# A change to a kernel

A Trainium2 kernel in raw Bass. Each change is traced through the code before it is run; then its result is given, and at the end why.

## The inputs

The reference program's inputs, by name, type and shape:

~~~text
x: float32 [64, 32, 512]
cond_128: float32 [64, 128]
fside_S_0: float32 [32]
L0_cond_W0: float32 [128, 128]
L0_cond_b0: float32 [128]
L0_cond_W1: float32 [128, 128]
L0_cond_b1: float32 [128]
L0_cond_W2: float32 [128, 8]
L0_cond_b2: float32 [8]
L0_cond_weight: float32 [8, 32, 32, 1]
L0_cond_bias_k: float32 [8, 32]
L0_ffn_W_org: float32 [512, 512]
L0_ffn_lora_down: float32 [8, 512, 64]
L0_ffn_lora_up: float32 [8, 64, 512]
L0_ffn_lora_keys: float32 [8, 128]
L0_ffn_Wq: float32 [128, 512]
L1_cond_weight: float32 [32, 8, 9]
L1_cond_c_weight: float32 [32, 128]
L1_ffn_up: float32 [16, 32, 128]
L1_ffn_down: float32 [16, 128, 32]
L1_ffn_perm: int32 [512]
~~~

## The kernel

This version passes the check below.

~~~python
from contextlib import ExitStack
import numpy as np
import concourse.bass as bass
from concourse import mybir
ALU = mybir.AluOpType
ACT = mybir.ActivationFunctionType
AX = mybir.AxisListType
F32 = mybir.dt.float32
F32R = mybir.dt.float32r
I32 = mybir.dt.int32
P = 128
B, C, L = 64, 32, 512
E, R, KD = 8, 64, 128
NK = 8
H, DH, MH = 16, 32, 128
TAPS, CG = 9, 8
PH = 4
M = L // PH
BG = P // C
NG = 2
NCH = B // (BG * NG)
TN = P * NG
CB = BG * NG
BANK = 512
TPB = BANK // TN
NL = (E * R // P) // TPB
HPB = BANK // TN
NB = H // HPB
HT = H * DH // P
HPT = P // DH
GR = 8
KR = GR // HPB
EARLY = 3
SCORE_SCALE = 1.0 / (C * float(KD) ** 0.5)
assert NCH % 2 == 0 and NG == 2 and NL == 2
TAPB = 3
PACK_A = dict(condT=B, W0=P, W1=P, W2=NK, b0=1, b1=1, cwT=C, side=C, b2=NK, ident=P)
PACK_B = dict(keysT=E, Wq=L, W3=TAPB * P, dn=H * DH)
def offsets(pack):
    at, out = 0, {}
    for name, n in pack.items():
        out[name] = (at, at + n)
        at += n
    return out, at
def adaln_ffn(nc, x, pack_a, pack_b, wK, Wt, down, up, upf, idx, out):
    col_a, width_a = offsets(PACK_A)
    col_b, width_b = offsets(PACK_B)
    ctx = ExitStack()
    with ctx:
        def sb(name, shape, dt=F32):
            return ctx.enter_context(nc.sbuf_tensor(name, shape, dt))
        def sem(name):
            return ctx.enter_context(nc.semaphore(name))
        def bank(name):
            return ctx.enter_context(nc.psum_tensor(name, [P, BANK], F32))
        ps_a = [bank("ps_a0"), bank("ps_a1")]
        ps_b = [bank("ps_b0"), bank("ps_b1")]
        ps_up = [bank("ps_up0"), bank("ps_up1")]
        ps_dn = bank("ps_dn")
        ps_c = bank("ps_c")
        pa = sb("pa", [P, width_a])
        pb = sb("pb", [P, width_b])
        def A(name):
            return pa[:, col_a[name][0]:col_a[name][1]]
        def Bp(name):
            return pb[:, col_b[name][0]:col_b[name][1]]
        wK_sb = sb("wK_sb", [NK, C * C + C])
        warm = sb("warm", [P, 2])
        stage_w = sb("stage_w", [P, 4, PH * L])
        Wt_h, Wt_l = sb("Wt_h", [P, PH, L], F32R), sb("Wt_l", [P, PH, L], F32R)
        dw_h, dw_l = sb("dw_h", [P, PH, L], F32R), sb("dw_l", [P, PH, L], F32R)
        up_h, up_l = sb("up_h", [P, PH, L], F32R), sb("up_l", [P, PH, L], F32R)
        upf_s = sb("upf_s", [P, H, MH], F32R)
        mixer = sb("mixer", [P, B // BG, P])
        mix_bias = sb("mix_bias", [P, B * C])
        conv_bias = sb("conv_bias", [P, B * C])
        kern = sb("kern", [B, C * C])
        kern_b, ctx_b = sb("kern_b", [B, C]), sb("ctx_b", [B, C])
        route = sb("route", [P, PH, E])
        h1, h2 = sb("h1", [P, B]), sb("h2", [P, B])
        lg, att = sb("lg", [B, NK]), sb("att", [B, NK])
        attT = sb("attT", [NK, B])
        stat = sb("stat", [B, 4])
        index = sb("index", [P, H + HT], I32)
        ig = index[:, 0:H]
        isc = index[:, H:H + HT]
        xs = sb("xs", [P, NG, L])
        xr = sb("xr", [P, NG, L])
        yf = sb("yf", [P, 2, L])
        y_h, y_l = sb("y_h", [P, PH, TN], F32R), sb("y_l", [P, PH, TN], F32R)
        ysum = sb("ysum", [P, PH, CB])
        sc_st = sb("sc_st", [CB, 4])
        coef_e = sb("coef_e", [CB, E])
        coef = sb("coef", [CB, E])
        coef_b = sb("coef_b", [CB, E, R])
        coefT = sb("coefT", [P, PH, CB])
        hf = sb("hf", [P, 2, TPB, TN])
        h_h, h_l = sb("h_h", [P, PH, TN], F32R), sb("h_l", [P, PH, TN], F32R)
        x1 = sb("x1", [P, NG, L])
        x1p = sb("x1p", [P, CB, M + 2])
        zf = sb("zf", [P, 2, BANK])
        z_h, z_l = sb("z_h", [P, PH, TN], F32R), sb("z_l", [P, PH, TN], F32R)
        x1T = sb("x1T", [P, PH, TN])
        gat = sb("gat", [P, GR, TN], F32R)
        act = sb("act", [P, KR, BANK])
        oT = sb("oT", [P, 2, TN])
        ztab = [nc.dram_tensor(f"ztab{n}", (2 * L, TN), F32, kind="Internal").ap() for n in range(2)]
        kern_tab = nc.dram_tensor("kern_tab", (B, C * C), F32, kind="Internal").ap()
        kern_b_tab = nc.dram_tensor("kern_b_tab", (1, B * C), F32, kind="Internal").ap()
        ctx_b_tab = nc.dram_tensor("ctx_b_tab", (1, B * C), F32, kind="Internal").ap()
        s_pa, s_pb, s_wk, s_idx = sem("pack_a_in"), sem("pack_b_in"), sem("kernels_in"), sem("index_in")
        s_wd, s_ww, s_wu, s_wf = sem("down_in"), sem("worg_in"), sem("up_in"), sem("heads_up_in")
        s_one = sem("warm_set")
        s_mz = sem("mixer_zeroed")
        s_pz = sem("pads_zeroed")
        s_cp = sem("cond_product")
        s_cg = sem("cond_gelu")
        s_dv = sem("vector_setup")
        s_ce = sem("cond_exp")
        s_kp = sem("kernel_products")
        s_kc, s_cc_b = sem("kernels_copied"), sem("context_added")
        s_kt, s_bt, s_ct_b = sem("kernels_stored"), sem("mix_bias_stored"), sem("conv_bias_stored")
        s_mx = sem("mixers_in")
        s_mb = [sem("mix_bias_in_first"), sem("mix_bias_in")]
        s_cb = sem("conv_bias_in")
        s_rp, s_rt = sem("route_product"), sem("route_set")
        s_hw, s_lw = sem("weights_high"), sem("weights_low")
        s_x = [sem(f"x_in{g}") for g in range(NG)]
        s_xc = sem("x_kept")
        s_mix, s_yf, s_yh, s_yl, s_ys = sem("mixed"), sem("y_full"), sem("y_high"), sem("y_low"), sem("y_summed")
        s_yu = sem("y_multiplied")
        s_sc, s_sm, s_se, s_sr = sem("scores"), sem("scores_max"), sem("scores_exp"), sem("scores_recip")
        s_cf, s_ct, s_cc = sem("coef_ready"), sem("coef_turned"), sem("coefT_copied")
        s_lo, s_hf, s_hh, s_hl = sem("lora_down"), sem("h_full"), sem("h_high"), sem("h_low")
        s_bu, s_x1 = sem("base_and_up"), sem("x1_ready")
        s_xp = [sem(f"x1_phases{g}") for g in range(NG)]
        s_cv, s_zf, s_zh, s_zl = sem("convolved"), sem("z_full"), sem("z_high"), sem("z_low")
        s_xt, s_xe = sem("x1_turned"), sem("x1T_copied")
        s_xo = [sem(f"x1T_out{g}") for g in range(NG)]
        s_zt = [sem(f"z_table{g}") for g in range(NG)]
        s_g = [sem(f"gathered{s}") for s in range(GR)]
        s_up, s_ga, s_dn, s_oe = sem("heads_up"), sem("activated"), sem("heads_down"), sem("oT_copied")
        s_so = [sem(f"scattered{s}") for s in range(2)]
        s_ix = sem("index_stepped")
        def before(eng, s, value):
            if not isinstance(value, int) or value > 0:
                eng.wait_ge(s, value)
        def there(j):
            return not isinstance(j, int) or 0 <= j < NCH
        block = ctx.enter_context(nc.Block())
        @block.sync
        def _(sp):
            def load_x(i, g):
                before(sp, s_mix, NG * (i - 1) + g + 1)
                before(sp, s_xc, NG * (i - 1) + g + 1)
                sp.dma_start(xs[:, g, :], x[bass.ds((i * NG + g) * P, P), :]).then_inc(s_x[g], 16)
            def phases(i, g):
                sp.wait_ge(s_x1, NG * i + g + 1)
                before(sp, s_xt, NG * (i - 1) + g + 1)
                for b in range(BG):
                    sp.dma_start(x1p[:, BG * g + b, 1:1 + M],
                                 x1[C * b:C * b + C, g, :].rearrange("c (r m) -> c r m", r=PH)).then_inc(s_xp[g], 16)
            def store_z(j, g, odd):
                if g == 0:
                    for s in range(GR):
                        before(sp, s_g[s], 16 * (H // GR) * (j - 1))
                cols = slice(P * g, P * g + P)
                sp.wait_ge(s_zh, NG * j + g + 1)
                sp.dma_start(ztab[odd][0:L, cols].rearrange("(m r) t -> m r t", r=PH),
                             z_h[:, :, cols].bitcast(F32)).then_inc(s_zt[g], 16)
                sp.wait_ge(s_zl, NG * j + g + 1)
                sp.dma_start(ztab[odd][L:2 * L, cols].rearrange("(m r) t -> m r t", r=PH),
                             z_l[:, :, cols].bitcast(F32)).then_inc(s_zt[g], 16)
                sp.wait_ge(s_xe, NG * j + g + 1)
                sp.dma_start(out[:, bass.ds(j * TN + P * g, P)].rearrange("(m r) t -> m r t", r=PH),
                             x1T[:, :, cols]).then_inc(s_xo[g], 16)
            def chunk(i, odd, more=True):
                for g in range(NG):
                    if there(i - 1):
                        store_z(i - 1, g, 1 - odd)
                    if more:
                        load_x(i + 1, g)
                for g in range(NG):
                    phases(i, g)
            sp.dma_start(pa[:, :], pack_a).then_inc(s_pa, 16)
            sp.dma_start(wK_sb[:, :], wK).then_inc(s_wk, 16)
            sp.dma_start(index[:, :], idx).then_inc(s_idx, 16)
            for g in range(NG):
                load_x(0, g)
            sp.dma_start(stage_w[:, 0, :], down).then_inc(s_wd, 16)
            sp.dma_start(pb[:, :], pack_b).then_inc(s_pb, 16)
            sp.dma_start(stage_w[:, 1, :], Wt).then_inc(s_ww, 16)
            sp.wait_ge(s_kc, 3)
            sp.dma_start(kern_tab[:, :], kern[:, :]).then_inc(s_kt, 16)
            sp.dma_start(kern_b_tab.rearrange("a (b o) -> (a b) o", b=B), kern_b[:, :]).then_inc(s_bt, 16)
            sp.wait_ge(s_mz, 1)
            sp.wait_ge(s_kt, 16)
            for q in range(BG):
                sp.dma_start(mixer[C * q:C * q + C, :, C * q:C * q + C],
                             kern_tab.rearrange("(g q) (i o) -> q i g o", q=BG, i=C)[q]).then_inc(s_mx, 16)
            sp.wait_ge(s_bt, 16)
            for s, cols in zip(s_mb, (slice(0, TN), slice(TN, B * C))):
                sp.dma_start(mix_bias[:, cols], kern_b_tab[:, cols].broadcast_to([P, cols.stop - cols.start])
                             ).then_inc(s, 16)
            sp.dma_start(stage_w[:, 2, :], up).then_inc(s_wu, 16)
            for q in range(HPT):
                sp.dma_start(stage_w[DH * q:DH * q + DH, 3, :], upf).then_inc(s_wf, 16)
            sp.wait_ge(s_cc_b, 1)
            sp.dma_start(ctx_b_tab.rearrange("a (b o) -> (a b) o", b=B), ctx_b[:, :]).then_inc(s_ct_b, 16)
            sp.wait_ge(s_ct_b, 16)
            sp.dma_start(conv_bias[:, :], ctx_b_tab.broadcast_to([P, B * C])).then_inc(s_cb, 16)
            sp.wait_ge(s_pz, 1)
            for i in range(3):
                chunk(i, i % 2)
            with sp.Fori(3, NCH - 2, 2) as i:
                chunk(i, 1)
                chunk(i + 1, 0)
            chunk(NCH - 1, 1, more=False)
            for g in range(NG):
                store_z(NCH - 1, g, 1)
            for g in range(NG):
                sp.wait_ge(s_xo[g], 16 * NCH)
            for s in range(2):
                sp.wait_ge(s_so[s], 16 * (HT // 2) * NCH)
        @block.gpsimd
        def _(pool):
            limit = pool.alloc_register("limit")
            def value(v):
                if isinstance(v, int):
                    return v
                pool.reg_mov(limit, v)
                return limit
            def gather(j, h, odd):
                free = value(NB * j + (h - GR) // HPB + 1 if h >= GR else NB * (j - 1) + (h + H - GR) // HPB + 1)
                pool.wait_ge(s_ix, 3)
                before(pool, s_up, free)
                pool.indirect_dma_start(
                    out=gat[:, h % GR, :].bitcast(F32), out_offset=None, in_=ztab[odd],
                    in_offset=bass.IndirectOffsetOnAxis(ap=ig[:, h:h + 1], axis=0),
                ).then_inc(s_g[h % GR], 16)
            def scatter(j, t):
                ready = value(HT * j + t + 1)
                pool.wait_ge(s_ix, 3)
                pool.wait_ge(s_oe, ready)
                pool.indirect_dma_start(
                    out=out.rearrange("l (c t) -> (l c) t", t=TN),
                    out_offset=bass.IndirectOffsetOnAxis(ap=isc[:, t:t + 1], axis=0),
                    in_=oT[:, t % 2, :], in_offset=None, compute_op=ALU.add,
                ).then_inc(s_so[t % 2], 16)
            def chunk(j, odd):
                for g in range(NG):
                    pool.wait_ge(s_zt[g], 32 * (j + 1))
                for h in range(GR):
                    gather(j, h, odd)
                if not isinstance(j, int) or j > 0:
                    scatter(j - 1, HT - 1)
                for h in range(GR, GR + HPT):
                    gather(j, h, odd)
                if not isinstance(j, int) or j > 0:
                    done = value(16 * (HT // 2) * j)
                    pool.wait_ge(s_ix, 3)
                    for s in range(2):
                        pool.wait_ge(s_so[s], done)
                    pool.tensor_scalar(isc[:, :], isc[:, :], 1.0, None, ALU.add).then_inc(s_ix, 1)
                    pool.wait_ge(s_ix, j + 3)
                for g in range(NG):
                    pool.wait_ge(s_xo[g], 16 * (j + 1))
                scatter(j, 0)
                for h in range(GR + HPT, H):
                    gather(j, h, odd)
                for t in range(1, HT - 1):
                    scatter(j, t)
            pool.memset(mixer[:, :, :], 0.0).then_inc(s_mz, 1)
            pool.memset(x1p[:, :, :], 0.0).then_inc(s_pz, 1)
            pool.wait_ge(s_idx, 16)
            pool.wait_ge(s_mz, 1)
            pool.wait_ge(s_pz, 1)
            for n, q in enumerate((1, 3)):
                rows = slice(DH * q, DH * q + DH)
                pool.tensor_scalar(ig[rows, :], ig[rows, :], float(L), None, ALU.add).then_inc(s_ix, 1)
                pool.wait_ge(s_ix, n + 1)
            pool.tensor_scalar(isc[:, :], isc[:, :], float(NCH), None, ALU.mult).then_inc(s_ix, 1)
            pool.wait_ge(s_ix, 3)
            chunk(0, 0)
            with pool.Fori(1, NCH - 1, 2) as j:
                chunk(j, 1)
                chunk(j + 1, 0)
            chunk(NCH - 1, 1)
            scatter(NCH - 1, HT - 1)
        @block.scalar
        def _(sc):
            def high(dst, src, s, value):
                sc.wait_ge(s, value)
                sc.copy(dst, src).then_inc(s_hw, 1)
            def y_high(i, g):
                if g == 0:
                    before(sc, s_bu, NG * (i - 1) + 1)
                else:
                    before(sc, s_yu, i)
                sc.wait_ge(s_yf, NG * i + g + 1)
                sc.copy(y_h[:, :, P * g:P * g + P],
                        yf[:, g, :].rearrange("p (r t) -> p r t", r=PH)).then_inc(s_yh, 1)
            def scores_exp(i):
                sc.wait_ge(s_sm, 2 * (i + 1))
                sc.activation(coef_e[:, :], ps_c[0:CB, 0:E], ACT.Exp, bias=sc_st[:, 1:2],
                              scale=SCORE_SCALE, accum_out=sc_st[:, 2:3]).then_inc(s_se, 1)
            def z_high(j, g):
                before(sc, s_zt[g], 32 * j)
                sc.wait_ge(s_zf, NG * j + g + 1)
                sc.copy(z_h[:, :, P * g:P * g + P].rearrange("p r (b o) -> p r b o", b=BG),
                        zf[:, g, :].rearrange("p (b r o) -> p r b o", b=BG, r=PH)).then_inc(s_zh, 1)
                before(sc, s_xo[g], 16 * j)
                sc.wait_ge(s_xt, NG * j + g + 1)
                sc.copy(x1T[:, :, P * g:P * g + P].rearrange("p r (b o) -> p r b o", b=BG),
                        ps_b[g][:, :].rearrange("p (b o r) -> p r b o", b=BG, r=PH)).then_inc(s_xe, 1)
            def h_high(i, n):
                before(sc, s_bu, NG * i)
                sc.wait_ge(s_hf, NL * i + n + 1)
                sc.copy(h_h[:, TPB * n:TPB * n + TPB, :], hf[:, n, :, :]).then_inc(s_hh, 1)
            def gelu(j, k):
                sc.wait_ge(s_up, NB * j + k + 1)
                if k >= KR:
                    sc.wait_ge(s_dn, HT * j + (k - KR) * HPB // HPT + 1)
                sc.activation(act[:, k % KR, :], ps_up[k % 2][:, :], ACT.Gelu).then_inc(s_ga, 1)
            def out_tile(j, t):
                sc.wait_ge(s_dn, HT * j + t + 1)
                before(sc, s_so[t % 2], 16 * ((HT // 2) * j + t // 2))
                sc.copy(oT[:, t % 2, :], ps_dn[:, 0:TN]).then_inc(s_oe, 1)
            def keep_x(i, g):
                sc.wait_ge(s_x[g], 16 * (i + 1))
                before(sc, s_x1, NG * (i - 1) + g + 1)
                sc.copy(xr[:, g, :], xs[:, g, :]).then_inc(s_xc, 1)
            def late_heads(j, k):
                if there(j):
                    gelu(j, k)
                    if k % 2 == 0:
                        out_tile(j, k // 2 - 1)
            def next_y(i, j):
                for g in range(NG):
                    if there(i):
                        y_high(i, g)
                    if there(j):
                        gelu(j, g)
                if there(i):
                    scores_exp(i)
                if there(j):
                    for k in range(NG, EARLY):
                        gelu(j, k)
                    out_tile(j, 0)
            def chunk(i):
                z_high(i - 1, 0)
                late_heads(i - 2, 3)
                for g in range(NG):
                    keep_x(i, g)
                h_high(i, 0)
                late_heads(i - 2, 4)
                z_high(i - 1, 1)
                late_heads(i - 2, 5)
                h_high(i, 1)
                late_heads(i - 2, 6)
                late_heads(i - 2, 7)
                if there(i - 2):
                    out_tile(i - 2, HT - 1)
                next_y(i + 1, i - 1)
            sc.wait_ge(s_one, 1)
            sc.activation(warm[:, 1:2], warm[:, 0:1], ACT.Gelu)
            sc.wait_ge(s_pa, 16)
            sc.wait_ge(s_cp, 1)
            sc.activation(h1[:, :], ps_c[:, 0:B], ACT.Gelu, bias=A("b0")).then_inc(s_cg, 1)
            sc.wait_ge(s_cp, 2)
            sc.activation(h2[:, :], ps_dn[:, 0:B], ACT.Gelu, bias=A("b1")).then_inc(s_cg, 1)
            sc.wait_ge(s_dv, 3)
            sc.activation(att[:, :], lg[:, :], ACT.Exp, bias=stat[:, 0:1],
                          accum_out=stat[:, 1:2]).then_inc(s_ce, 1)
            high(dw_h[:, :, :].rearrange("p r n -> p (r n)"), stage_w[:, 0, :], s_wd, 16)
            high(Wt_h[:, :, :].rearrange("p r n -> p (r n)"), stage_w[:, 1, :], s_ww, 16)
            for g in range(NG):
                keep_x(0, g)
            for g in range(NG):
                y_high(0, g)
            scores_exp(0)
            high(up_h[:, :, :].rearrange("p r n -> p (r n)"), stage_w[:, 2, :], s_wu, 16)
            for n in range(NL):
                h_high(0, n)
            high(upf_s[:, :, :].rearrange("p h m -> p (h m)"), stage_w[:, 3, :], s_wf, 16 * HPT)
            next_y(1, -1)
            for i in range(1, 3):
                chunk(i)
            with sc.Fori(3, NCH - 1) as i:
                chunk(i)
            chunk(NCH - 1)
            z_high(NCH - 1, 0)
            late_heads(NCH - 2, 3)
            z_high(NCH - 1, 1)
            for k in range(4, NB):
                late_heads(NCH - 2, k)
            out_tile(NCH - 2, HT - 1)
            for k in range(NB):
                gelu(NCH - 1, k)
                if k and k % 2 == 0:
                    out_tile(NCH - 1, k // 2 - 1)
            out_tile(NCH - 1, HT - 1)
        @block.vector
        def _(ve):
            def low(dst, src, high_part, n):
                ve.wait_ge(s_hw, n)
                ve.tensor_tensor(dst, src, high_part.bitcast(F32), ALU.subtract).then_inc(s_lw, 1)
            def y_full(i, g):
                ve.wait_ge(s_mix, NG * i + g + 1)
                bias = mix_bias[:, bass.ds(i * TN + P * g, P)].unsqueeze(1).broadcast_to([P, PH, P])
                ve.tensor_tensor(yf[:, g, :].rearrange("p (r t) -> p r t", r=PH),
                                 ps_a[g][:, :].rearrange("p (r t) -> p r t", r=PH), bias,
                                 ALU.add).then_inc(s_yf, 1)
                ve.wait_ge(s_yf, NG * i + g + 1)
                ve.tensor_reduce(ysum[:, :, BG * g:BG * g + BG],
                                 yf[:, g, :].rearrange("p (r b o) -> p r b o", r=PH, b=BG),
                                 AX.X, ALU.add).then_inc(s_ys, 1)
            def y_low(i, g):
                ve.wait_ge(s_yh, NG * i + g + 1)
                cols = slice(P * g, P * g + P)
                ve.tensor_tensor(y_l[:, :, cols], yf[:, g, :].rearrange("p (r t) -> p r t", r=PH),
                                 y_h[:, :, cols].bitcast(F32), ALU.subtract).then_inc(s_yl, 1)
            def scores_softmax(i):
                ve.wait_ge(s_sc, i + 1)
                ve.reduce_max(sc_st[:, 0:1], ps_c[0:CB, 0:E], AX.X).then_inc(s_sm, 1)
                ve.wait_ge(s_sm, 2 * i + 1)
                ve.tensor_scalar(sc_st[:, 1:2], sc_st[:, 0:1], -SCORE_SCALE, None, ALU.mult).then_inc(s_sm, 1)
                ve.wait_ge(s_se, i + 1)
                ve.reciprocal(sc_st[:, 3:4], sc_st[:, 2:3]).then_inc(s_sr, 1)
                ve.wait_ge(s_sr, i + 1)
                ve.tensor_scalar(coef_b[:, :, :], coef_e[:, :].unsqueeze(2).broadcast_to([CB, E, R]),
                                 sc_st[:, 3:4], None, ALU.mult).then_inc(s_cf, 1)
            def coef_turned(i):
                ve.wait_ge(s_ct, i + 1)
                ve.tensor_copy(coefT[:, :, :],
                               ps_c[:, P:P + PH * CB].rearrange("p (t b) -> p t b", t=PH)).then_inc(s_cc, 1)
            def z_full(j, g, bank=ps_a[0]):
                ve.wait_ge(s_cv, NG * j + g + 1)
                bias = conv_bias[:, bass.ds(j * TN + P * g, P)].rearrange("p (b o) -> p b o", b=BG)
                ve.tensor_tensor(zf[:, g, :].rearrange("p (b r o) -> p b r o", b=BG, r=PH),
                                 bank[:, :].rearrange("p (b r o) -> p b r o", b=BG, r=PH),
                                 bias.unsqueeze(2).broadcast_to([P, BG, PH, C]), ALU.add).then_inc(s_zf, 1)
            def z_low(j, g):
                before(ve, s_zt[g], 32 * j)
                ve.wait_ge(s_zh, NG * j + g + 1)
                ve.tensor_tensor(z_l[:, :, P * g:P * g + P].rearrange("p r (b o) -> p r b o", b=BG),
                                 zf[:, g, :].rearrange("p (b r o) -> p r b o", b=BG, r=PH),
                                 z_h[:, :, P * g:P * g + P].bitcast(F32).rearrange("p r (b o) -> p r b o", b=BG),
                                 ALU.subtract).then_inc(s_zl, 1)
            def h_full(i, n, bank=ps_a[1]):
                ve.wait_ge(s_lo, NL * i + n + 1)
                ve.wait_ge(s_cc, i + 1)
                by = coefT[:, TPB * n:TPB * n + TPB, :].unsqueeze(3).broadcast_to([P, TPB, CB, C])
                ve.tensor_tensor(hf[:, n, :, :].rearrange("p t (b o) -> p t b o", b=CB),
                                 bank[:, :].rearrange("p (t b o) -> p t b o", t=TPB, b=CB), by,
                                 ALU.mult).then_inc(s_hf, 1)
            def h_low(i, n):
                ve.wait_ge(s_hh, NL * i + n + 1)
                ve.tensor_tensor(h_l[:, TPB * n:TPB * n + TPB, :], hf[:, n, :, :],
                                 h_h[:, TPB * n:TPB * n + TPB, :].bitcast(F32), ALU.subtract).then_inc(s_hl, 1)
            def x1_sum(i, g):
                ve.wait_ge(s_bu, NG * i + g + 1)
                before(ve, s_xp[g], 16 * BG * i)
                ve.wait_ge(s_xc, NG * i + g + 1)
                ve.tensor_tensor(x1[:, g, :], ps_b[g][:, :], xr[:, g, :], ALU.add).then_inc(s_x1, 1)
            def chunk(i, more=True):
                z_full(i - 1, 0)
                z_low(i - 1, 0)
                coef_turned(i)
                h_full(i, 0)
                h_low(i, 0)
                z_full(i - 1, 1)
                z_low(i - 1, 1)
                h_full(i, 1)
                h_low(i, 1)
                sums(i, more)
            def sums(i, more=True):
                x1_sum(i, 0)
                if more:
                    for g in range(NG):
                        y_full(i + 1, g)
                    for g in range(NG):
                        y_low(i + 1, g)
                    scores_softmax(i + 1)
                x1_sum(i, 1)
            ve.memset(warm[:, :], 0.0).then_inc(s_one, 1)
            ve.wait_ge(s_cp, 3)
            ve.tensor_tensor(lg[:, :], ps_c[0:B, P:P + NK], A("b2")[0:B, :], ALU.add).then_inc(s_dv, 1)
            ve.wait_ge(s_dv, 1)
            ve.reduce_max(stat[:, 2:3], lg[:, :], AX.X).then_inc(s_dv, 1)
            ve.wait_ge(s_dv, 2)
            ve.tensor_scalar(stat[:, 0:1], stat[:, 2:3], -1.0, None, ALU.mult).then_inc(s_dv, 1)
            ve.wait_ge(s_ce, 1)
            ve.reciprocal(stat[:, 3:4], stat[:, 1:2]).then_inc(s_dv, 1)
            ve.wait_ge(s_dv, 4)
            ve.tensor_scalar(lg[:, :], att[:, :], stat[:, 3:4], None, ALU.mult).then_inc(s_dv, 1)
            ve.wait_ge(s_cp, 4)
            ve.tensor_copy(attT[:, :], ps_dn[0:NK, P:P + B]).then_inc(s_dv, 1)
            ve.wait_ge(s_kp, 1)
            ve.tensor_tensor(ctx_b[:, :], ps_up[1][0:B, 0:C], A("side")[0:B, :], ALU.add).then_inc(s_cc_b, 1)
            ve.wait_ge(s_kp, 2)
            ve.tensor_copy(kern_b[:, :], ps_up[0][0:B, 0:C]).then_inc(s_kc, 1)
            for n in range(C * C // BANK):
                ve.wait_ge(s_kp, n + 3)
                ve.tensor_copy(kern[:, BANK * n:BANK * n + BANK], ps_b[n][0:B, :]).then_inc(s_kc, 1)
            low(dw_l[:, :, :].rearrange("p r n -> p (r n)"), stage_w[:, 0, :],
                dw_h[:, :, :].rearrange("p r n -> p (r n)"), 1)
            ve.wait_ge(s_rp, 1)
            ve.tensor_copy(route[:, :, :], ps_up[0][:, P:P + PH * E].rearrange("p (r e) -> p r e", r=PH)).then_inc(s_rt, 1)
            low(Wt_l[:, :, :].rearrange("p r n -> p (r n)"), stage_w[:, 1, :],
                Wt_h[:, :, :].rearrange("p r n -> p (r n)"), 2)
            ve.wait_ge(s_mb[0], 16)
            for g in range(NG):
                y_full(0, g)
                y_low(0, g)
            scores_softmax(0)
            low(up_l[:, :, :].rearrange("p r n -> p (r n)"), stage_w[:, 2, :],
                up_h[:, :, :].rearrange("p r n -> p (r n)"), 3)
            coef_turned(0)
            for n in range(NL):
                h_full(0, n, ps_a[n])
                h_low(0, n)
            low(upf_s[2 * DH:P, :, :].rearrange("p h m -> p (h m)"), stage_w[2 * DH:P, 3, :],
                upf_s[2 * DH:P, :, :].rearrange("p h m -> p (h m)"), 4)
            ve.wait_ge(s_mb[1], 16)
            sums(0)
            ve.wait_ge(s_cb, 16)
            chunk(1)
            with ve.Fori(2, NCH - 1) as i:
                chunk(i)
            chunk(NCH - 1, more=False)
            for g in range(NG):
                z_full(NCH - 1, g, ps_a[g])
                z_low(NCH - 1, g)
        @block.tensor
        def _(pe):
            mm = pe.matmul
            def mix(i, g):
                pe.wait_ge(s_x[g], 16 * (i + 1))
                if g == 0:
                    before(pe, s_zf, NG * (i - 1))
                else:
                    before(pe, s_hf, NL * i)
                for r in range(PH):
                    last = mm(ps_a[g][:, P * r:P * r + P], xs[:, g, P * r:P * r + P],
                              mixer[:, i * NG + g, :], start=True, stop=True)
                last.then_inc(s_mix, 1)
            def scores(i):
                pe.wait_ge(s_ys, NG * (i + 1))
                before(pe, s_cc, i)
                for r in range(PH):
                    last = mm(ps_c[0:CB, 0:E], ysum[:, r, :], route[:, r, :], start=r == 0, stop=r == PH - 1)
                last.then_inc(s_sc, 1)
            def turn_coef(i):
                pe.wait_ge(s_cf, i + 1)
                for t in range(PH):
                    last = mm(ps_c[:, P + CB * t:P + CB * t + CB], coef_b[:, 2 * t:2 * t + 2, :],
                              A("ident")[0:CB, 0:CB], start=True, stop=True)
                last.then_inc(s_ct, 1)
            def conv(j, g, last_chunk=False):
                pe.wait_ge(s_xp[g], 16 * BG * (j + 1))
                bank = ps_a[g if last_chunk else 0]
                if g == 0 and not last_chunk:
                    pe.wait_ge(s_yf, NG * (j + 1) + 1)
                elif bank is ps_a[0]:
                    before(pe, s_zf, NG * j + g)
                else:
                    pe.wait_ge(s_hf, NL * (j + 1))
                for b in range(BG):
                    for k in range(TAPB):
                        last = mm(bank[:, P * b:P * b + P], x1p[:, BG * g + b, k:k + M],
                                  Bp("W3")[:, P * k:P * k + P], start=k == 0, stop=k == TAPB - 1)
                last.then_inc(s_cv, 1)
                pe.wait_ge(s_x1, NG * j + g + 1)
                for b in range(BG):
                    last = pe.transpose(ps_b[g][:, P * b:P * b + P], x1p[:, BG * g + b, 1:1 + M], A("ident"))
                last.then_inc(s_xt, 1)
            def split_product(dst, lh, ll, rh, rl, start, stop):
                mm(dst, lh, rh, start=start, stop=False)
                mm(dst, lh, rl, start=False, stop=False)
                return mm(dst, ll, rh, start=False, stop=stop)
            def lora_down(i, n, bank=ps_a[1]):
                if n == 0 or bank is ps_a[0]:
                    pe.wait_ge(s_yh, NG * (i + 1))
                    pe.wait_ge(s_yl, NG * (i + 1))
                    pe.wait_ge(s_yf, NG * (i + 1))
                elif there(i - 1):
                    pe.wait_ge(s_hf, NL * i + n)
                for t in range(TPB):
                    w = slice(P * (TPB * n + t), P * (TPB * n + t) + P)
                    for r in range(PH):
                        last = split_product(bank[:, TN * t:TN * t + TN], dw_h[:, r, w], dw_l[:, r, w],
                                             y_h[:, r, :], y_l[:, r, :], r == 0, r == PH - 1)
                last.then_inc(s_lo, 1)
            def up_head(j, h):
                k = h // HPB
                pe.wait_ge(s_g[h % GR], 16 * ((H // GR) * j + h // GR + 1))
                if h % HPB == 0 and k >= 2:
                    pe.wait_ge(s_ga, NB * j + k - 1)
                at = TN * (h % HPB)
                last = mm(ps_up[k % 2][:, at:at + TN], upf_s[:, h, :], gat[:, h % GR, :], start=True, stop=True)
                if h % HPB == HPB - 1:
                    last.then_inc(s_up, 1)
            def down_heads(j, t):
                pe.wait_ge(s_ga, NB * j + (t + 1) * HPT // HPB)
                before(pe, s_oe, HT * j + t)
                for q in range(HPT):
                    h = HPT * t + q
                    at = TN * (h % HPB)
                    last = mm(ps_dn[DH * q:DH * q + DH, 0:TN], Bp("dn")[:, DH * h:DH * h + DH],
                              act[:, (h // HPB) % KR, at:at + TN], start=True, stop=True)
                last.then_inc(s_dn, 1)
            def pair(j, k):
                if there(j):
                    for h in range(HPB * k, HPB * k + HPB):
                        up_head(j, h)
            def base_up(i, g, others=(), steps=range(2 * PH)):
                first = isinstance(i, int) and i == 0
                cols = slice(P * g, P * g + P)
                for s in steps:
                    r = s % PH
                    if s == 0 and first:
                        pe.wait_ge(s_yh, g + 1)
                        pe.wait_ge(s_yl, g + 1)
                        pe.wait_ge(s_lw, 2)
                    elif s == 0:
                        pe.wait_ge(s_xe, NG * (i - 1) + g + 1)
                    if s == PH and g == 0:
                        pe.wait_ge(s_hh, NL * (i + 1))
                        pe.wait_ge(s_hl, NL * (i + 1))
                        if first:
                            pe.wait_ge(s_lw, 3)
                    src = (y_h, y_l, Wt_h, Wt_l) if s < PH else (h_h, h_l, up_h, up_l)
                    last = split_product(ps_b[g][:, :], src[0][:, r, cols], src[1][:, r, cols],
                                         src[2][:, r, :], src[3][:, r, :], s == 0, s == 2 * PH - 1)
                    if s == 2 * PH - 1:
                        last.then_inc(s_bu, 1)
                    if s == PH - 1 and g == NG - 1:
                        last.then_inc(s_yu, 1)
                    for at, work, *which in others:
                        if at == s:
                            work(*which)
            def down(j, t):
                if there(j):
                    down_heads(j, t)
            def chunk(i, more=True):
                conv(i - 1, 0)
                pair(i - 2, 3)
                turn_coef(i)
                lora_down(i, 0)
                down(i - 2, 1)
                pair(i - 2, 4)
                conv(i - 1, 1)
                pair(i - 2, 5)
                lora_down(i, 1)
                down(i - 2, 2)
                pair(i - 2, 6)
                base_up(i, 0, [(1, pair, i - 2, 7), (4, down, i - 2, 3)])
                if more:
                    for g in range(NG):
                        mix(i + 1, g)
                after = [(1, pair, i - 1, 0), (3, pair, i - 1, 1), (6, down, i - 1, 0), (7, pair, i - 1, 2)]
                if more:
                    after.append((4, scores, i + 1))
                base_up(i, 1, after)
            pe.wait_ge(s_pa, 16)
            mm(ps_c[:, 0:B], A("W0"), A("condT"), start=True, stop=True).then_inc(s_cp, 1)
            pe.wait_ge(s_cg, 1)
            mm(ps_dn[:, 0:B], A("W1"), h1[:, :], start=True, stop=True).then_inc(s_cp, 1)
            pe.wait_ge(s_cg, 2)
            mm(ps_c[0:B, P:P + NK], h2[:, :], A("W2"), start=True, stop=True).then_inc(s_cp, 1)
            pe.wait_ge(s_dv, 5)
            pe.transpose(ps_dn[0:NK, P:P + B], lg[:, :], A("ident")[0:B, 0:B]).then_inc(s_cp, 1)
            mm(ps_up[1][0:B, 0:C], A("condT"), A("cwT"), start=True, stop=True).then_inc(s_kp, 1)
            pe.wait_ge(s_dv, 6)
            pe.wait_ge(s_wk, 16)
            mm(ps_up[0][0:B, 0:C], attT[:, :], wK_sb[:, C * C:C * C + C], start=True, stop=True).then_inc(s_kp, 1)
            for n in range(C * C // BANK):
                mm(ps_b[n][0:B, :], attT[:, :], wK_sb[:, BANK * n:BANK * n + BANK],
                   start=True, stop=True).then_inc(s_kp, 1)
            pe.wait_ge(s_pb, 16)
            pe.wait_ge(s_kc, 1)
            for r in range(PH):
                last = mm(ps_up[0][:, P + E * r:P + E * r + E], Bp("Wq")[:, P * r:P * r + P], Bp("keysT"),
                          start=True, stop=True)
            last.then_inc(s_rp, 1)
            pe.wait_ge(s_mx, 16 * BG)
            for g in range(NG):
                mix(0, g)
            base_up(0, 0, steps=range(PH))
            pe.wait_ge(s_rt, 1)
            scores(0)
            pe.wait_ge(s_lw, 1)
            lora_down(0, 0, ps_a[0])
            turn_coef(0)
            lora_down(0, 1, ps_a[1])
            base_up(0, 1, steps=range(PH))
            base_up(0, 0, steps=range(PH, 2 * PH))
            for g in range(NG):
                mix(1, g)
            base_up(0, 1, [(PH + 1, scores, 1)], range(PH, 2 * PH))
            pe.wait_ge(s_lw, 4)
            chunk(1)
            with pe.Fori(2, NCH - 1) as i:
                chunk(i)
            chunk(NCH - 1, more=False)
            conv(NCH - 1, 0, last_chunk=True)
            pair(NCH - 2, 3)
            conv(NCH - 1, 1, last_chunk=True)
            down(NCH - 2, 1)
            pair(NCH - 2, 4)
            pair(NCH - 2, 5)
            down(NCH - 2, 2)
            pair(NCH - 2, 6)
            pair(NCH - 2, 7)
            down(NCH - 2, 3)
            for k in range(NB):
                pair(NCH - 1, k)
                if k and k % 2 == 0:
                    down(NCH - 1, k // 2 - 1)
            down(NCH - 1, HT - 1)
def phased(a, axis):
    a = np.moveaxis(a, axis, -1)
    a = a.reshape(*a.shape[:-1], M, PH).swapaxes(-1, -2).reshape(*a.shape[:-1], L)
    return np.moveaxis(a, -1, axis)
def conv_blocks(w):
    out = np.zeros((C, PH, TAPB, PH, C), w.dtype)
    for o in range(C):
        rows = slice(o // CG * CG, o // CG * CG + CG)
        for rp in range(PH):
            for k in range(TAPB):
                for r in range(PH):
                    tap = PH * k + rp - r
                    if 0 <= tap < TAPS:
                        out[rows, rp, k, r, o] = w[o, :, tap]
    return out.reshape(P, TAPB * P)
def by_partition(a):
    return a.reshape(-1, P, a.shape[1]).swapaxes(0, 1).reshape(P, -1)
def kernel(**inputs):
    import concourse.bacc as bacc
    from concourse.bass_utils import run_bass_kernel_spmd
    a = {k: np.asarray(v) for k, v in inputs.items()}
    perm = a["L1_ffn_perm"]
    pack_a = [a["cond_128"].T, a["L0_cond_W0"], a["L0_cond_W1"], a["L0_cond_W2"], a["L0_cond_b0"][:, None],
              a["L0_cond_b1"][:, None], a["L1_cond_c_weight"].T, np.tile(a["fside_S_0"], (P, 1)),
              np.tile(a["L0_cond_b2"], (P, 1)), np.eye(P, dtype=np.float32)]
    pack_b = [a["L0_ffn_lora_keys"].T, phased(a["L0_ffn_Wq"], 1), conv_blocks(a["L1_cond_weight"]),
              a["L1_ffn_down"].transpose(1, 0, 2).reshape(MH, H * DH)]
    arrays = {
        "x": phased(a["x"].reshape(B * C, L), 1),
        "pack_a": np.concatenate(pack_a, 1),
        "pack_b": np.concatenate(pack_b, 1),
        "wK": np.concatenate([a["L0_cond_weight"][..., 0].swapaxes(1, 2).reshape(NK, C * C), a["L0_cond_bias_k"]], 1),
        "Wt": by_partition(phased(phased(a["L0_ffn_W_org"].T, 0), 1)),
        "down": by_partition(phased(a["L0_ffn_lora_down"].transpose(1, 0, 2).reshape(L, E * R), 0)),
        "up": by_partition(phased(a["L0_ffn_lora_up"].reshape(E * R, L), 1)),
        "upf": a["L1_ffn_up"].transpose(1, 0, 2).reshape(DH, H * MH),
        "idx": np.concatenate([np.tile(perm.reshape(H, DH).T, (HPT, 1)), perm.reshape(HT, P).T], 1),
    }
    nc = bacc.Bacc("TRN2", target_bir_lowering=False, num_devices=1)
    feed, args = {}, []
    for name, v in arrays.items():
        v = feed[f"in_{name}"] = np.ascontiguousarray(v)
        args.append(nc.dram_tensor(f"in_{name}", v.shape, mybir.dt.from_np(v.dtype), kind="ExternalInput").ap())
    args.append(nc.dram_tensor("out_t", (L, B * C), F32, kind="ExternalOutput").ap())
    adaln_ffn(nc, *args)
    r = run_bass_kernel_spmd(nc, [feed], core_ids=[0])
    return np.ascontiguousarray(r.results[0]["out_t"].T.reshape(B, C, L))
~~~

## The check

Each version is built for the chip and then run in the instruction-level simulator with its race detector on. The run must end, and the outputs must be finite and agree with the reference within bounds. A version can fail by a data race, a semaphore race, a deadlock, NaN or inf, wrong values, a read of memory that it has not written, or a refusal by the build. The simulator fills memory that was never written with NaN and refuses most reads of bytes that still belong to an earlier tile. The race detector takes semaphore waits and drains, with what follows from them, as order. Queue order serves between TensorE's matmuls and transposes, except in the row-tile case below; on another engine it does not order a compute instruction's write after an earlier compute instruction's read, whatever the distance. It also counts as data races, when nothing orders them, two engines on one PSUM bank and 32-partition quadrant, reads included; two matmuls from different row tiles of one tiling mode into one bank and quadrant; and two Pool instructions in which different Q7 cores both read or both write the same 16 partitions, the cores being counted from each operand's start partition. A wait on an engine's compute instruction covers its earlier compute instructions. Most reads of SBUF or PSUM bytes last written under another tensor's name are refused, padding included.

## Change 1, to the kernel above

~~~diff
--- before.py
+++ after.py
@@ -31,6 +31,7 @@
 GR = 8
 KR = GR // HPB
 EARLY = 3
+WARM = 3
 SCORE_SCALE = 1.0 / (C * float(KD) ** 0.5)
 assert NCH % 2 == 0 and NG == 2 and NL == 2
 TAPB = 3
@@ -71,19 +72,22 @@
         dw_h, dw_l = sb("dw_h", [P, PH, L], F32R), sb("dw_l", [P, PH, L], F32R)
         up_h, up_l = sb("up_h", [P, PH, L], F32R), sb("up_l", [P, PH, L], F32R)
         upf_s = sb("upf_s", [P, H, MH], F32R)
+        upf_x = sb("upf_x", [P, H // HPB, MH], F32R)
         mixer = sb("mixer", [P, B // BG, P])
         mix_bias = sb("mix_bias", [P, B * C])
         conv_bias = sb("conv_bias", [P, B * C])
-        kern = sb("kern", [B, C * C])
+        kern = sb("kern", [P, BANK])
         kern_b, ctx_b = sb("kern_b", [B, C]), sb("ctx_b", [B, C])
         route = sb("route", [P, PH, E])
         h1, h2 = sb("h1", [P, B]), sb("h2", [P, B])
         lg, att = sb("lg", [B, NK]), sb("att", [B, NK])
         attT = sb("attT", [NK, B])
         stat = sb("stat", [B, 4])
-        index = sb("index", [P, H + HT], I32)
+        index = sb("index", [P, H + H // HPB + HT], I32)
         ig = index[:, 0:H]
-        isc = index[:, H:H + HT]
+        ig_pair = index[:, H:H + H // HPB]
+        isc = index[:, H + H // HPB:]
+        isc_last = sb("isc_last", [P, HT], I32)
         xs = sb("xs", [P, NG, L])
         xr = sb("xr", [P, NG, L])
         yf = sb("yf", [P, 2, L])
@@ -125,6 +129,7 @@
         s_cb = sem("conv_bias_in")
         s_rp, s_rt = sem("route_product"), sem("route_set")
         s_hw, s_lw = sem("weights_high"), sem("weights_low")
+        s_hx, s_lx = sem("pairs_high"), sem("pairs_low")
         s_x = [sem(f"x_in{g}") for g in range(NG)]
         s_xc = sem("x_kept")
         s_mix, s_yf, s_yh, s_yl, s_ys = sem("mixed"), sem("y_full"), sem("y_high"), sem("y_low"), sem("y_summed")
@@ -190,8 +195,8 @@
             sp.dma_start(stage_w[:, 0, :], down).then_inc(s_wd, 16)
             sp.dma_start(pb[:, :], pack_b).then_inc(s_pb, 16)
             sp.dma_start(stage_w[:, 1, :], Wt).then_inc(s_ww, 16)
-            sp.wait_ge(s_kc, 3)
-            sp.dma_start(kern_tab[:, :], kern[:, :]).then_inc(s_kt, 16)
+            sp.wait_ge(s_kc, 2)
+            sp.dma_start(kern_tab.rearrange("b (h n) -> h b n", n=BANK), kern[:, :]).then_inc(s_kt, 16)
             sp.dma_start(kern_b_tab.rearrange("a (b o) -> (a b) o", b=B), kern_b[:, :]).then_inc(s_bt, 16)
             sp.wait_ge(s_mz, 1)
             sp.wait_ge(s_kt, 16)
@@ -225,29 +230,37 @@
         @block.gpsimd
         def _(pool):
             limit = pool.alloc_register("limit")
+            SET = 4
             def value(v):
                 if isinstance(v, int):
                     return v
                 pool.reg_mov(limit, v)
                 return limit
+            def gather_pair(k):
+                pool.wait_ge(s_ix, SET)
+                pool.wait_ge(s_up, NB * (NCH - 2) + (H - GR + k) // HPB + 1)
+                pool.indirect_dma_start(
+                    out=gat[:, k, :].bitcast(F32), out_offset=None, in_=ztab[1],
+                    in_offset=bass.IndirectOffsetOnAxis(ap=ig_pair[:, k:k + 1], axis=0),
+                ).then_inc(s_g[k], 16)
             def gather(j, h, odd):
                 free = value(NB * j + (h - GR) // HPB + 1 if h >= GR else NB * (j - 1) + (h + H - GR) // HPB + 1)
-                pool.wait_ge(s_ix, 3)
+                pool.wait_ge(s_ix, SET)
                 before(pool, s_up, free)
                 pool.indirect_dma_start(
                     out=gat[:, h % GR, :].bitcast(F32), out_offset=None, in_=ztab[odd],
                     in_offset=bass.IndirectOffsetOnAxis(ap=ig[:, h:h + 1], axis=0),
                 ).then_inc(s_g[h % GR], 16)
-            def scatter(j, t):
+            def scatter(j, t, index=isc):
                 ready = value(HT * j + t + 1)
-                pool.wait_ge(s_ix, 3)
+                pool.wait_ge(s_ix, SET)
                 pool.wait_ge(s_oe, ready)
                 pool.indirect_dma_start(
                     out=out.rearrange("l (c t) -> (l c) t", t=TN),
-                    out_offset=bass.IndirectOffsetOnAxis(ap=isc[:, t:t + 1], axis=0),
+                    out_offset=bass.IndirectOffsetOnAxis(ap=index[:, t:t + 1], axis=0),
                     in_=oT[:, t % 2, :], in_offset=None, compute_op=ALU.add,
                 ).then_inc(s_so[t % 2], 16)
-            def chunk(j, odd):
+            def chunk(j, odd, scatters=HT - 1):
                 for g in range(NG):
                     pool.wait_ge(s_zt[g], 32 * (j + 1))
                 for h in range(GR):
@@ -258,35 +271,48 @@
                     gather(j, h, odd)
                 if not isinstance(j, int) or j > 0:
                     done = value(16 * (HT // 2) * j)
-                    pool.wait_ge(s_ix, 3)
+                    pool.wait_ge(s_ix, SET)
                     for s in range(2):
                         pool.wait_ge(s_so[s], done)
-                    pool.tensor_scalar(isc[:, :], isc[:, :], 1.0, None, ALU.add).then_inc(s_ix, 1)
-                    pool.wait_ge(s_ix, j + 3)
+                    pool.tensor_scalar(isc, isc, 1.0, None, ALU.add).then_inc(s_ix, 1)
+                    pool.wait_ge(s_ix, j + SET)
                 for g in range(NG):
                     pool.wait_ge(s_xo[g], 16 * (j + 1))
                 scatter(j, 0)
                 for h in range(GR + HPT, H):
                     gather(j, h, odd)
-                for t in range(1, HT - 1):
+                for t in range(1, scatters):
                     scatter(j, t)
             pool.memset(mixer[:, :, :], 0.0).then_inc(s_mz, 1)
             pool.memset(x1p[:, :, :], 0.0).then_inc(s_pz, 1)
             pool.wait_ge(s_idx, 16)
             pool.wait_ge(s_mz, 1)
             pool.wait_ge(s_pz, 1)
+            pool.tensor_scalar(isc_last[:, :], isc, float(NCH), float(NCH - 1), ALU.mult, ALU.add).then_inc(s_ix, 1)
+            pool.wait_ge(s_ix, 1)
+            pool.tensor_scalar(isc, isc, float(NCH), None, ALU.mult).then_inc(s_ix, 1)
+            pool.wait_ge(s_ix, 2)
             for n, q in enumerate((1, 3)):
                 rows = slice(DH * q, DH * q + DH)
-                pool.tensor_scalar(ig[rows, :], ig[rows, :], float(L), None, ALU.add).then_inc(s_ix, 1)
-                pool.wait_ge(s_ix, n + 1)
-            pool.tensor_scalar(isc[:, :], isc[:, :], float(NCH), None, ALU.mult).then_inc(s_ix, 1)
-            pool.wait_ge(s_ix, 3)
+                low_rows = index[rows, 0:H + H // HPB]
+                pool.tensor_scalar(low_rows, low_rows, float(L), None, ALU.add).then_inc(s_ix, 1)
+                pool.wait_ge(s_ix, n + 3)
             chunk(0, 0)
-            with pool.Fori(1, NCH - 1, 2) as j:
+            with pool.Fori(1, NCH - 3, 2) as j:
                 chunk(j, 1)
                 chunk(j + 1, 0)
-            chunk(NCH - 1, 1)
-            scatter(NCH - 1, HT - 1)
+            chunk(NCH - 3, 1)
+            chunk(NCH - 2, 0, scatters=2)
+            for g in range(NG):
+                pool.wait_ge(s_zt[g], 32 * NCH)
+            for k in range(NB):
+                gather_pair(k)
+                if k % HT == HT - 1:
+                    scatter(NCH - 2, 2 + k // HT)
+            for g in range(NG):
+                pool.wait_ge(s_xo[g], 16 * NCH)
+            for t in range(HT):
+                scatter(NCH - 1, t, isc_last)
         @block.scalar
         def _(sc):
             def high(dst, src, s, value):
@@ -383,6 +409,8 @@
             for n in range(NL):
                 h_high(0, n)
             high(upf_s[:, :, :].rearrange("p h m -> p (h m)"), stage_w[:, 3, :], s_wf, 16 * HPT)
+            sc.copy(upf_x[2 * DH:P, :, :], stage_w[2 * DH:P, 3, :].rearrange("p (k h m) -> p k h m", h=HPB, m=MH)[:, :, 1, :]
+                    ).then_inc(s_hx, 1)
             next_y(1, -1)
             for i in range(1, 3):
                 chunk(i)
@@ -500,9 +528,8 @@
             ve.tensor_tensor(ctx_b[:, :], ps_up[1][0:B, 0:C], A("side")[0:B, :], ALU.add).then_inc(s_cc_b, 1)
             ve.wait_ge(s_kp, 2)
             ve.tensor_copy(kern_b[:, :], ps_up[0][0:B, 0:C]).then_inc(s_kc, 1)
-            for n in range(C * C // BANK):
-                ve.wait_ge(s_kp, n + 3)
-                ve.tensor_copy(kern[:, BANK * n:BANK * n + BANK], ps_b[n][0:B, :]).then_inc(s_kc, 1)
+            ve.wait_ge(s_kp, 3)
+            ve.tensor_copy(kern[:, :], ps_b[0][:, :]).then_inc(s_kc, 1)
             low(dw_l[:, :, :].rearrange("p r n -> p (r n)"), stage_w[:, 0, :],
                 dw_h[:, :, :].rearrange("p r n -> p (r n)"), 1)
             ve.wait_ge(s_rp, 1)
@@ -522,6 +549,10 @@
                 h_low(0, n)
             low(upf_s[2 * DH:P, :, :].rearrange("p h m -> p (h m)"), stage_w[2 * DH:P, 3, :],
                 upf_s[2 * DH:P, :, :].rearrange("p h m -> p (h m)"), 4)
+            ve.tensor_tensor(upf_x[0:2 * DH, :, :],
+                             stage_w[0:2 * DH, 3, :].rearrange("p (k h m) -> p k h m", h=HPB, m=MH)[:, :, 0, :],
+                             upf_s[0:2 * DH, :, :].rearrange("p (k h) m -> p k h m", h=HPB)[:, :, 0, :].bitcast(F32),
+                             ALU.subtract).then_inc(s_lx, 1)
             ve.wait_ge(s_mb[1], 16)
             sums(0)
             ve.wait_ge(s_cb, 16)
@@ -601,6 +632,16 @@
                 last = mm(ps_up[k % 2][:, at:at + TN], upf_s[:, h, :], gat[:, h % GR, :], start=True, stop=True)
                 if h % HPB == HPB - 1:
                     last.then_inc(s_up, 1)
+            def up_pair(k):
+                pe.wait_ge(s_g[k], 16 * ((H // GR) * (NCH - 1) + 1))
+                pe.wait_ge(s_ga, NB * (NCH - 1) + k - 1)
+                for q in range(HPB):
+                    rows = slice(2 * DH * q, 2 * DH * q + 2 * DH)
+                    mm(ps_up[k % 2][:, TN * q:TN * q + TN], upf_s[rows, HPB * k + q, :], gat[rows, k, :],
+                       start=True, stop=False)
+                    last = mm(ps_up[k % 2][:, TN * q:TN * q + TN], upf_x[rows, k, :], gat[rows, k, :],
+                              start=False, stop=True)
+                last.then_inc(s_up, 1)
             def down_heads(j, t):
                 pe.wait_ge(s_ga, NB * j + (t + 1) * HPT // HPB)
                 before(pe, s_oe, HT * j + t)
@@ -676,14 +717,17 @@
             pe.wait_ge(s_wk, 16)
             mm(ps_up[0][0:B, 0:C], attT[:, :], wK_sb[:, C * C:C * C + C], start=True, stop=True).then_inc(s_kp, 1)
             for n in range(C * C // BANK):
-                mm(ps_b[n][0:B, :], attT[:, :], wK_sb[:, BANK * n:BANK * n + BANK],
-                   start=True, stop=True).then_inc(s_kp, 1)
+                last = mm(ps_b[0][B * n:B * n + B, :], attT[:, :], wK_sb[:, BANK * n:BANK * n + BANK],
+                          start=True, stop=True)
+            last.then_inc(s_kp, 1)
             pe.wait_ge(s_pb, 16)
             pe.wait_ge(s_kc, 1)
             for r in range(PH):
                 last = mm(ps_up[0][:, P + E * r:P + E * r + E], Bp("Wq")[:, P * r:P * r + P], Bp("keysT"),
                           start=True, stop=True)
             last.then_inc(s_rp, 1)
+            for _ in range(WARM):
+                mm(ps_dn[:, :], A("ident"), Bp("Wq"), start=True, stop=True)
             pe.wait_ge(s_mx, 16 * BG)
             for g in range(NG):
                 mix(0, g)
@@ -714,8 +758,10 @@
             pair(NCH - 2, 6)
             pair(NCH - 2, 7)
             down(NCH - 2, 3)
+            pe.wait_ge(s_hx, 1)
+            pe.wait_ge(s_lx, 1)
             for k in range(NB):
-                pair(NCH - 1, k)
+                up_pair(k)
                 if k and k % 2 == 0:
                     down(NCH - 1, k // 2 - 1)
             down(NCH - 1, HT - 1)
@@ -755,7 +801,9 @@
         "down": by_partition(phased(a["L0_ffn_lora_down"].transpose(1, 0, 2).reshape(L, E * R), 0)),
         "up": by_partition(phased(a["L0_ffn_lora_up"].reshape(E * R, L), 1)),
         "upf": a["L1_ffn_up"].transpose(1, 0, 2).reshape(DH, H * MH),
-        "idx": np.concatenate([np.tile(perm.reshape(H, DH).T, (HPT, 1)), perm.reshape(HT, P).T], 1),
+        "idx": np.concatenate([
+            np.tile(perm.reshape(H, DH).T, (HPT, 1)),
+            np.repeat(perm.reshape(H // HPB, HPB, 1, DH), 2, 2).reshape(H // HPB, P).T, perm.reshape(HT, P).T], 1),
     }
     nc = bacc.Bacc("TRN2", target_bir_lowering=False, num_devices=1)
     feed, args = {}, []
~~~

### Trace

1. The diff by hunk.
 - `WARM = 3` is new; `upf_x` [128, 8, 128] F32R and `isc_last` [128, 4] are new; `kern` becomes [128, 512]; `index` grows by 8 columns `ig_pair`.
 - Semaphores `s_hx` and `s_lx` are new.
 - SP: the `s_kc` wait falls to 2, and `kern_tab` is stored through a rearranged pattern.
 - Pool: `SET = 4`, `gather_pair`, an `index` argument of `scatter`, a `scatters` count, a new setup, and a rewritten tail.
 - Scalar: one copy into `upf_x[64:128]`.
 - Vector: one copy of `ps_b[0]` to `kern`, and one subtract into `upf_x[0:64]`.
 - TensorE: `up_pair`, kernel products packed into `ps_b[0]`, WARM matmuls into `ps_dn`, and a tail that uses `up_pair`.
 - Host: `idx` gains the paired columns.

2. Constants. BG = 4, NCH = 8, TN = 256, BANK = 512, HPB = 2, NB = 8, HT = 4, GR = 8. `kern` drops from 4096 to 2048 bytes per partition. `upf_x` adds 8*128*4 = 4096 bytes, and the index tiles add tens of bytes. Growth is about 2 KiB, so the space sum is skipped.

3. Kernel products. For n = 0, 1 the matmuls write `ps_b[0][64n:64n+64, :]` from `attT` (8 rows starting at partition 0). Do the two conflict? They are column positions 0 and 64 with the same row position, and they fill disjoint quadrants. `s_kp` now reaches 3, and the vector copy waits for 3. `s_kc` counts kern_b as 1 and kern as 2, which is what SP awaits. Partition 64h+b of `kern` holds columns 512h onward of row b, and the DRAM pattern `h b n` visits [2, 64, 512] in that order. A DMA whose sides differ in shape already occurs in `phases`. The later write of `ps_b[0]` by `base_up(0, 0)` comes after `s_mx`, which follows the store, which follows the copy. This closes.

4. WARM. `mm(ps_dn[:, :], A("ident"), Bp("Wq"))` writes a full bank. Earlier readers of `ps_dn` are the h2 activation (`s_cg` 2) and the attT copy (`s_dv` 6); both values were awaited by TensorE. `Wq` is covered by `s_pb`. The next reader is `out_tile`, after `down_heads` with start=True. No conflict follows.

5. Index setup. `isc_last` = isc*8 + 7 at `s_ix` 1, isc*8 at 2, then rows 32:64 and 96:128 of 24 columns gain L at 3 and 4. Each is followed by a wait. `isc` is a separate column range, so it does not receive L. In `chunk(j)` the increment gives j+4, matching `j + SET`: j = 1 gives 5, j = 6 gives 10. For the last chunk isc_last = perm*8+7, the row of chunk 7. Correct.

6. Pool loop. Fori(1, 5, 2) runs j = 1, 3, covering chunks 1 to 4; chunks 5 and 6 follow. `chunk(6, 0, scatters=2)` issues scatter 0 and 1, and the tail issues 2 at k = 3 and 3 at k = 7. All four are present. Can the tail stall? `gather_pair(k)` waits `s_up >= 48 + (8+k)//2 + 1`: k = 0 gives 53 and k = 7 gives 56, all from chunk 6 pairs that TensorE issues before `up_pair`. Scatter(6,2) waits `s_oe` 27, whose `out_tile` needs only scatter(6,0). No cycle appears.

7. Gather counts. Slot k has received 2 gathers for each of 7 chunks, 14*16; the pair gather makes 15*16. `up_pair` awaits 16*(2*7+1) = 240. Its source `ztab[1]` is chunk 7's table, guarded by `s_zt >= 256`.

8. Who writes `upf_x`? Scalar writes rows 64:128 with head 2k+1 high, after the `s_wf` wait in `high`. Vector writes rows 0:64 with head 2k minus its rounding, after `s_hw` 4 in `low`. TensorE awaits `s_hx` and `s_lx` before the first `up_pair`. The gathered rows are z_h, z_l of head 2k in 0:64 and of head 2k+1 in 64:128. `upf_s` rows 64:128 hold the low part by then (`s_lw` 4). Thus high plus low meets each head, and the arithmetic agrees.

9. `up_pair` bank reuse. It waits `s_ga >= 56 + k - 1`: k = 0 gives 55 (chunk 6, pair 6) and k = 7 gives 62. These free `ps_up[k % 2]`, so scalar reads of the bank are ordered.

10. Do the four matmuls inside one `up_pair` respect row tiles? `rows = slice(2 * DH * q, 2 * DH * q + 2 * DH)`: q = 0 gives partitions 0:64, q = 1 gives 64:128. Both operands take these rows, so the contraction is 64 and the row positions are 0 and 64. The Trainium skill's tensor engine page says the row position comes from where the operands start in SBUF. The old `up_head` used all 128 rows.

11. The outputs: q = 0 writes `ps_up[k % 2][:, 0:256]`, q = 1 writes `ps_up[k % 2][:, 256:512]`. In fp32 these are bytes 0 to 1023 and 1024 to 2047 of one 2 KiB bank, on all four quadrants. Is there a wait between the last q = 0 matmul and the first q = 1 matmul? The two waits stand before the loop; the body holds none, and the only increment follows q = 1. The Trainium skill's PSUM page states that different row tiles cannot access one bank at the same time and that software must synchronise them; two such writes into one bank and quadrant raise a collision, even at different columns. Queue order does not serve across row tiles of one tiling mode in one bank and quadrant.

12. Does anything separate them indirectly? The second q = 0 matmul shares row position 0 with the first, so queue order covers that pair, but not q = 0 against q = 1. Nothing between q = 0 and q = 1 passes through another engine. The situation recurs for all eight k. Crossing k to k+1 changes bank, so the fault lies within each k.

13. Would a refusal come earlier? Row start 64 with 64 rows is a permitted position, and free size 256 fits the bank. The new F32R operand `upf_x` is produced through an F32R-typed tile by scalar and vector, as `upf_s` is. No printed line indicates a refusal.

14. Weighing. Values, counts and progress close. The certain fault is the unsynchronised pair of row tiles in one bank and quadrants, first met in `up_pair(0)` at the tail. The forecast is a data race reported as a PSUM conflict between the q = 0 and q = 1 matmuls.

Verdict before the run: it fails with a data race (chance of passing: 5 in 100).

### Result

The version failed with a data race.

~~~text
PsumBankConflict: PSUM bank conflict (core 0): PE WRITE(ps_up0) and the earlier PE WRITE(ps_up0) both use PSUM bank 4, partitions 0-31, and nothing orders them: the earlier instruction is PE instruction #1393 and engine PE is only synchronized with PE instructions through #1387. PSUM collision: two Tensor Engine matmuls from different row tiles (stationary operands at SBUF partitions 0 and 64, tiling mode 64x128) write the same PSUM bank quadrant (partitions 0-127 and 0-127) without ordering. The PE array runs different row tiles of one tiling mode concurrently; on trn2 this is NRT error 1004 (PSUM_COLLISION) at 4 or more fp32 columns per matmul and silently wrong sums at 1-2 columns.
Prior Instruction I-2782 :  PE Matmult out=[dt.float32@ps_up0_set:[[512, 128], [1, 256]]] in=[dt.float32r@gat_set:[[2048, 64], [1, 256]], dt.float32r@upf_x_set:[[1024, 64], [1, 128]]] start_tensor_calc=False stop_tensor_calc=True tile_size=(64, 128) tile_position=(0, 0) 
Current Instruction I-2783 :  PE Matmult out=[dt.float32@ps_up0_set+256:[[512, 128], [1, 256]]] in=[dt.float32r@gat_set+131072:[[2048, 64], [1, 256]], dt.float32r@upf_s_set+131200:[[2048, 64], [1, 128]]] start_tensor_calc=True stop_tensor_calc=False tile_size=(64, 128) tile_position=(64, 0) 
~~~

## Trying a fix

Steps 11 and 12 found this: I-2782 (row tile 0) and I-2783 (row tile 64, `ps_up0_set+256`) write bank 4 with no wait between them. The repair tried orders q = 1 after q = 0's completion; a semaphore inside `up_pair` does so for every `k`.

~~~diff
--- before.py
+++ after.py
@@ -131,4 +131,5 @@
         s_hw, s_lw = sem("weights_high"), sem("weights_low")
         s_hx, s_lx = sem("pairs_high"), sem("pairs_low")
+        s_rw = sem("row_tile_done")
         s_x = [sem(f"x_in{g}") for g in range(NG)]
         s_xc = sem("x_kept")
@@ -642,4 +643,7 @@
                     last = mm(ps_up[k % 2][:, TN * q:TN * q + TN], upf_x[rows, k, :], gat[rows, k, :],
                               start=False, stop=True)
+                    if q == 0:
+                        last.then_inc(s_rw, 1)
+                        pe.wait_ge(s_rw, k + 1)
                 last.then_inc(s_up, 1)
             def down_heads(j, t):
~~~

The second q = 0 matmul raises `s_rw` to k + 1 and covers the first, so q = 1 starts after both. Consecutive `k` use different banks, and `s_ga` orders the return to a bank two steps later. The wait counts an increment already issued, so it cannot deadlock. One semaphore is added and no space. The remaining risk is a fault in the unreached tail, in paired indices or the last scatters; their counts and rows close when recounted. Chance of passing: 88 in 100.

The patched version passed the check.

The pass confirms that the `s_rw` wait closes the conflict for all eight `k`, and that the tail behind it ends with values within bounds; the patched version was not run on a chip. It cures the fault. It gives up the overlap of the two row tiles within each `k`, which `up_pair` would otherwise allow. A separate bank for each head would keep that overlap, but `gelu` reads each pair from one bank, so it would have to change too.

## Why change 1 failed

The Trainium skill's PSUM page gives the rule: different row tiles may not access one bank and quadrant at the same time, disjoint columns included, and software must synchronise them. Before the change, `up_head` contracted over all 128 rows, so it had no second row tile.

A chip would be harmed too: the page reports error 1004 at four or more fp32 columns per matmul, and these write 256.

The trace in hindsight. The forecast was right. Step 11 decided it, with step 10 supplying the row positions and step 12 excluding indirect order. The failing run settles step 13, since the build took the 64-row operands at partition 64. It stopped at the conflict and so left the values and counts of steps 5 to 9 open; the patched version kept those lines and passed, which bears them out as far as the check reaches.

To carry over. When a change splits a matmul's contraction rows so that two matmuls of one tiling mode start at different SBUF partitions, check that their outputs lie in different PSUM banks or quadrants, or that a semaphore wait or a drain orders them; disjoint columns of one bank do not suffice.
